# A change to a kernel

A Trainium2 kernel in raw Bass. Each change is traced through the code before it is run; then its result is given, and at the end why.

## The inputs

From the reference program:

~~~python
kernel_name = 'mk_gnn_resnorm_d2_gnn_r16_7bb477'
~~~

The reference program's inputs, by name, type and shape:

~~~text
x: float32 [625, 512]
src: int32 [10000]
dst: int32 [10000]
edge_attr_128: float32 [10000, 128]
edge_type_2: int32 [10000]
L0_gnn_W1: float32 [512, 640]
L0_gnn_b1: float32 [512]
L0_gnn_W2: float32 [512, 512]
L0_gnn_b2: float32 [512]
L0_gnn_W_ih: float32 [1536, 512]
L0_gnn_W_hh: float32 [1536, 512]
L0_gnn_b_ih: float32 [1536]
L0_gnn_b_hh: float32 [1536]
L0_gnn_gamma: float32 [512]
L0_gnn_beta: float32 [512]
L0_gnn_run_mean: float32 [512]
L0_gnn_run_var: float32 [512]
L1_gnn_basis1: float32 [30, 512, 512]
L1_gnn_att1: float32 [2, 30]
L1_gnn_gate_w1: float32 [2, 512, 1]
L1_gnn_root1: float32 [512, 512]
L1_gnn_bias1: float32 [512]
L1_gnn_basis2: float32 [30, 512, 512]
L1_gnn_att2: float32 [2, 30]
L1_gnn_gate_w2: float32 [2, 512, 1]
L1_gnn_root2: float32 [512, 512]
L1_gnn_bias2: float32 [512]
~~~

## The kernel

This version passes the check below. Parts that the changes do not touch are left out, as marked.

~~~python
from contextlib import ExitStack
import numpy as np
import concourse.bass as bass
from concourse import mybir
from concourse.alu_op_type import AluOpType as ALU
ACT = mybir.ActivationFunctionType
AX = mybir.AxisListType
F32 = mybir.dt.float32
F32R = mybir.dt.float32r
F16 = mybir.dt.float16
BF16 = mybir.dt.bfloat16
I32 = mybir.dt.int32
P = 128
N = 625
NT = 5
NP = NT * P
E = 10000
ET = 80
H = 512
KT = H // P
ED = 128
BASES = 30
REL = 2
UNIT = 4
UNITS = ET // UNIT
BEFORE = NT + UNITS + 1
EA_BANKS = (5, 7, 6, 6)
EARLY = 3
WIN = 32
WINS = NP // WIN
FOLD = P // WIN
# ... lines 32 to 40 left out
BLK = 8
OVER = BASES - GROUP
ROWS = 8
CONSTS = 4
WT = H // (BLK * ROWS)
HALF = NP // 2
RN = REL * NP
EXACT = 4096
PACK = 8
GPACK = 128
BN_EPS = 1e-5
LN_EPS = 1e-5
# ... lines 53 to 93 stand in the diff
class Jobs:
    def __init__(self):
        self.list = plan_jobs()
        self.at = {name: n for n, (name, _) in enumerate(self.list)}
        self.drains = {}
        count = {"A": 0, "V": 0}
# ... lines 100 to 106 stand in the diff
def gnn_kernel(nc, t):
    jobs = Jobs()
    ctx = ExitStack()
    with ctx:
        def sb(name, shape, dt=F32):
            return ctx.enter_context(nc.sbuf_tensor(name, shape, dt))
        def sem(name):
            return ctx.enter_context(nc.semaphore(name))
# ... lines 115 to 121 stand in the diff
        CT_r = sb("CT_r", [P, NT, RN], F32R)
        basis = sb("basis", [P, SLOTS, QTR, 2, H])
        with nc.sbuf_tensor("R", [P, NT * H], F32) as R:
            pass
        xT_lo = sb("xT_lo", [P, KT, NP], F32R)
        with nc.sbuf_tensor("RT", [P, KT, NP], F32) as RT:
            pass
        xT_hi = sb("xT_hi", [P, KT, NP], F32R)
# ... lines 130 to 136 stand in the diff
        with (nc.sbuf_tensor("x_kept", [P, 4608], F32),
              nc.sbuf_tensor("rhi", [P, 2, UNIT, H], F32R) as rhi,
              nc.sbuf_tensor("rlo", [P, 2, UNIT, H], F32R) as rlo,
              nc.sbuf_tensor("oh", [P, 2, UNIT, P], F32R) as oh):
            pass
# ... lines 142 to 155 stand in the diff
        etyp = sb("etyp", [P, ET], I32)
        dstf = sb("dstf", [P, ET])
# ... lines 158 to 172 left out
        sprow = sb("sprow", [1, 2, ET])
        uspan = sb("uspan", [1, 3, UNITS])
# ... lines 175 to 193 stand in the diff
        spread = x1[0:GROUP, 2, 2 * P:3 * P]
        sel = sb("sel", [P, 2, 4, 32])
        gate = sb("gate", [P, 2, 2 * NT])
# ... lines 197 to 200 left out
        ps = ctx.enter_context(nc.psum_tensor("ps", [P, 8, 512], F32))
# ... lines 202 to 211 left out
        win_cnt = X[:, 14304:14304 + WINS]
        fold = X[:, 14160:14160 + WIN]
# ... lines 214 to 223 stand in the diff
        span_in = sem("span_in")
        const_in = sem("const_in")
# ... lines 226 to 228 left out
        x_in = sem("x_in")
        w1b_in = sem("w1b_in")
        rows_in = sem("rows_in")
# ... lines 232 to 238 stand in the diff
        root_in = sem("root_in")
        root_hi_ready = sem("root_hi_ready")
        root_ready = sem("root_ready")
        gate_in = [sem("gate_in0"), sem("gate_in1")]
        gate_sums = sem("gate_sums")
        gates_ready = sem("gates_ready")
        w_hi_in = sem("w_hi_in")
# ... lines 246 to 249 left out
        dve_step = sem("dve_step")
# ... lines 251 to 261 left out
        fold_ready = sem("fold_ready")
# ... lines 263 to 275 left out
        lo_ready = sem("lo_ready")
        oh_ready = sem("oh_ready")
# ... lines 278 to 284 stand in the diff
        bank_full = sem("bank_full")
        drained = {"A": sem("act_drained"), "V": sem("dve_drained")}
        basis_used = sem("basis_used")
        n_ready = sem("n_ready")
        x1_sum = sem("x1_sum")
        sd_ready = sem("sd_ready")
        x1_ready = sem("x1_ready")
        early_full = sem("early_full")
        early_drained = sem("early_drained")
        upper_ready = sem("upper_ready")
        flag_ready = sem("flag_ready")
        ct_rounded = sem("ct_rounded")
        out_ready = sem("out_ready")
        def drained_by(eng, name):
            e, n = jobs.drains[name]
            eng.wait_ge(drained[e], n)
        def full(eng, name):
            eng.wait_ge(bank_full, jobs.at[name] + 1)
# ... lines 303 to 329 left out
        def _(sp):
# ... lines 331 to 334 left out
            for a, b in ((halves[:], t["halves"]), (bias_raw, t["bias"]), (picks_raw, t["picks"])):
                sp.dma_start(a, b).then_inc(bias_in, 16)
            for group in range(2):
                one_each = t["att"].rearrange("(b c) l r -> b c (l r)", c=QTR)
                sp.dma_start(att_rows[:, group], one_each[group * OVER:group * OVER + GROUP, 0]
                             ).then_inc(att_in, 16)
# ... lines 341 to 347 stand in the diff
                    sp.dma_start(gate_rows[layer][r], src.broadcast_to([P, KT, P])).then_inc(gate_in[layer], 16)
            def store_sources(n):
                sp.wait_ge(u_drained, n + 1)
                sp.dma_start(t["u"][n * P:(n + 1) * P, :], u_sb[:, n]).then_inc(u_out, 16)
# ... lines 352 to 372 left out
            sp.wait_ge(early_full, EARLY)
            for half in range(SLOTS):
                rows_of_half = basis_rows(0, EARLY, half).rearrange("p (g n) -> p g n", g=4)
                slot = basis[:, half].rearrange("p g s o -> p g (s o)")
# ... lines 377 to 386 stand in the diff
                    _, layer, tile = name
                    for _ in range(2):
# ... lines 389 to 401 stand in the diff
                if name == ("out", 0, NT - 1):
                    full(sp, name)
                    sp.dma_start(W2T[:], t["root"][1]).then_inc(root_in, 16)
            for n in range(NT):
                sp.wait_ge(out_ready, n + 1)
                sp.dma_start(t["out"][n * P:(n + 1) * P, :], h1[:, n]).then_inc(y_out, 16)
# ... lines 408 to 410 left out
        def _(pool):
# ... lines 412 to 419 left out
            def load_w(layer, r, part, into, done):
                src = t["w"][layer].rearrange("w (g r k c s) h o -> r k c h (w g) s o", g=4, r=REL, k=KT, c=2)
# ... lines 422 to 433 stand in the diff
            for r in (1, 0):
                load_w(1, r, 0, w_hi, w_hi_in)
                load_w(1, r, 1, w_lo, w_lo_in[r])
        @block.scalar
        def _(act):
# ... lines 439 to 453 left out
            for w in range(WINS):
# ... lines 455 to 462 left out
                if w == 2:
                    act.wait_ge(att_ready, 1)
                    for layer in range(2):
                        for r in range(REL):
                            for group in range(2):
                                for s in range(2):
                                    last = nc.scalar.activation(
# ... lines 470 to 475 stand in the diff
                        nc.scalar.copy(early_ev[i][:, 0], ps[:, 3 + i % 2]).then_inc(upper_ready, 1)
                    if w == min(EARLY_AT[i] + 4, WINS - 1):
                        act.wait_ge(early_drained, i + 1)
                        act.dma_start(t["w"][0][i], early_ev[i][:].bitcast(F32)).then_inc(w_out, 16)
            for u in range(UNITS):
                act.wait_ge(sums_done, u + 1)
# ... lines 482 to 516 stand in the diff
                        for n in range(NT):
# ... lines 518 to 544 stand in the diff
                    nc.scalar.activation(gate[:, 1, 2 * m:2 * m + 2], gate[:, 1, 2 * m:2 * m + 2],
                                         ACT.Sigmoid).then_inc(gates_ready, 1)
                if name in (("M", 0, 1, 0), ("M", 1, NT - 1, 1)):
                    act.wait_ge(root_in, 16 * (name[1] + 1))
# ... lines 549 to 557 stand in the diff
        def _(dve):
            steps = [0]
            def step(ins):
                steps[0] += 1
                ins.then_inc(dve_step, 1)
                dve.wait_ge(dve_step, steps[0])
# ... lines 564 to 630 left out
            for w in range(WINS):
# ... lines 632 to 642 left out
                if w == 1:
                    dve.wait_ge(span_row, 1)
                    dve.tensor_reduce(maskc[:], ident[:].rearrange("p (b c) -> p c b", c=BLK), AX.X, ALU.add)
# ... lines 646 to 651 stand in the diff
                                                   in1=bias_raw, op0=ALU.mult, op1=ALU.add).then_inc(bias_ready, 1)
                for i in range(EARLY):
# ... lines 654 to 687 left out
            def unit(u, bounds):
# ... lines 689 to 696 left out
                with dve.If(end > first + 1):
                    with dve.Fori(first + 1, end) as j:
                        dve.wait_ge(next_free, j + before + (UNITS - u + 1))
                        one_hots(oh_next[:], u, j).then_inc(next_ready, 1)
                if u < UNITS - 1:
                    add_rows(u + 1, range(UNIT - 1))
# ... lines 703 to 713 stand in the diff
                dve.bn_aggr(mv[:, 0], stat[:, 0]).then_inc(x1_sum, 1)
                dve.wait_ge(sd_ready, turn + 1)
# ... lines 716 to 741 stand in the diff
                dve.nop().then_inc(gate_sums, 1)
            for name, e in jobs.list:
                kind = name[0]
                bank = ps[:, jobs.bank(name)]
# ... lines 746 to 770 stand in the diff
                    elif kind == "xT":
                        cols = slice(name[2] * P, (name[2] + 1) * P)
                        dve.wait_ge(upper_ready, jobs.upper[name])
                        ins = dve.tensor_tensor(xT_lo[:, :, cols], bank.rearrange("p (k n) -> p k n", k=KT),
                                                xT_hi[:, :, cols].bitcast(F32), ALU.subtract)
# ... lines 776 to 782 stand in the diff
                if kind == "out" and name[1] == 0:
                    drained_by(dve, name)
                    gate_products(1, name[2])
                if name in (("M", 0, 1, 0), ("M", 1, NT - 1, 1)):
                    dve.wait_ge(root_hi_ready, name[1] + 1)
# ... lines 788 to 805 stand in the diff
        @block.tensor
        def _(pe):
            pe.nop().then_inc(ea_done, 2 * UNIT)
            pe.nop().then_inc(sums_done, 2)
            pe.nop().then_inc(extra_free, GPACK + 1)
            pe.nop().then_inc(next_free, BEFORE + 1)
# ... lines 812 to 842 left out
            def compose(bank, layer, tile, groups=(0, 1)):
                for group in groups:
                    c = 2 * (layer * WT + tile) + group
                    pe.wait_ge(basis_in[c % SLOTS], 16 * (c // SLOTS + 1 + 3 * (c >= SLOTS * EARLY)))
                    for s2 in range(2):
                        s = 2 * group + s2
                        for g in range(4):
                            mm = pe.matmul(bank[32 * g:32 * g + 32], sel[:, layer, s],
                                           basis[:, c % SLOTS, g, s2], start=(s == 0), stop=(s == 3),
                                           tile_position=(0, 32 * g))
                    if group == 0:
                        mm.then_inc(basis_used, 1)
                return mm
# ... lines 856 to 946 left out
            bounds = windows(pe, UNITS - 1)
# ... lines 948 to 955 stand in the diff
                    mm = pe.matmul(bank, a[:, k, m * P:(m + 1) * P], w[:, k], start=(start and i == 0),
                                   stop=(stop and i == len(terms) - 1))
                return mm
            for n, (name, _) in enumerate(jobs.list):
# ... lines 960 to 963 left out
                if n >= 8:
                    drained_by(pe, jobs.list[n - 8][0])
                if name == ("M", 0, 0, 0):
                    pe.wait_ge(flag_ready, 1)
                    many = pe.value_load(flag[0:1, 0:1], min_val=0, max_val=1)
                if kind == "RT":
                    pe.wait_ge(r_drained, name[1] + 1)
# ... lines 971 to 1013 stand in the diff
                elif kind == "xT":
                    _, layer, m = name
                    if layer == 0:
                        pe.wait_ge(x1_ready, m + 1)
# ... lines 1018 to 1030 left out
                elif kind == "out":
# ... lines 1032 to 1037 left out
                    def sources(counts, dt):
                        for q in range(NT * REL):
                            n, r = q // REL, q % REL
                            if m == 0:
                                drained_by(pe, ("M", layer, n, r))
# ... lines 1043 to 1049 stand in the diff
                    with pe.If(many > 0):
                        sources(CT, F32)
                    continue
                mm.then_inc(bank_full, 1)
# ... lines 1054 to 1066 left out
    for part in range(3):
# ... lines 1068 to 1074 left out
        "picks": np.stack([np.ones((P, P), f32), np.tile((np.arange(P)[:, None] % 4 > 1).astype(f32), (1, P))], axis=1),
# ... lines 1076 to 1082 left out
        "xT": k_tiles(x.T),
# ... lines 1084 to 1086 left out
        "W2T": k_tiles(a["L0_gnn_W2"].T),
        "WihT": k_tiles(a["L0_gnn_W_ih"].T),
        "WhhT": k_tiles(a["L0_gnn_W_hh"].T),
# ... lines 1090 to 1102 left out
        "iota": np.tile(np.arange(RN, dtype=np.float16), (P, 1)),
# ... lines 1104 to 1107 left out
    ins = {f"in_{k}": np.ascontiguousarray(v) for k, v in arrays.items()}
# ... lines 1109 to 1121 left out
~~~

## The check

Each version is built for the chip and then run in the instruction-level simulator with its race detector on. The run must end, and the outputs must be finite and agree with the reference within bounds. A version can fail by a data race, a semaphore race, a deadlock, NaN or inf, wrong values, a read of memory that it has not written, or a refusal by the build. The simulator fills memory that was never written with NaN and refuses most reads of bytes that still belong to an earlier tile. The race detector takes semaphore waits and drains, with what follows from them, as order. Queue order serves between TensorE's matmuls and transposes, except in the row-tile case below; on another engine it does not order a compute instruction's write after an earlier compute instruction's read, whatever the distance. It also counts as data races, when nothing orders them, two engines on one PSUM bank and 32-partition quadrant, reads included; two matmuls from different row tiles of one tiling mode into one bank and quadrant; and two Pool instructions in which different Q7 cores both read or both write the same 16 partitions, the cores being counted from each operand's start partition. A wait on an engine's compute instruction covers its earlier compute instructions. Most reads of SBUF or PSUM bytes last written under another tensor's name are refused, padding included.

## Change 1, to the kernel above

~~~diff
--- before.py
+++ after.py
@@ -53,41 +53,49 @@
 W_AFTER_M = ((1, 1), (1, 4), (0, 3))
 SLOTS = 2
 GATHERS = 2 * UNIT
+PARTS = (("WihT", 0), ("WhhT", 0), ("WhhT", 2), ("WihT", 2), ("WihT", 1), ("WhhT", 1))
 def plan_jobs():
-    jobs = [(("RT", n), "AV"[n % 2]) for n in range(NT)]
-    jobs += [(("cnt", 0), "V"), (("cnt", 1), "V")]
-    jobs += [(("agg", o, h), "AV"[h]) for o in range(KT) for h in range(2)]
-    composed = [(("w", layer, tile), "V") for layer in range(2) for tile in range(WT)]
-    for _ in range(EARLY):
-        composed.pop(0)
-    jobs.insert(0, composed.pop(0))
+    composed = [("w", layer, tile) for layer in range(2) for tile in range(WT)][EARLY:]
+    jobs = []
+    def compose():
+        if composed:
+            jobs.append((composed.pop(0), "V"))
+    compose()
+    jobs += [(("RT", n), "V") for n in range(NT)]
+    jobs += [(("agg", o, h), "V") for o in range(KT) for h in range(2)]
+    compose()
     for n in range(NT):
         jobs.append((("r", n), "A"))
-        if n < NT - 1:
-            jobs.append(composed.pop(0))
+        if n in (1, 3):
+            compose()
+    for n in range(NT):
+        jobs.append((("hn", n), "V"))
+        if n == 0:
+            compose()
+    for n in range(NT):
+        jobs.append((("in", n), "V"))
+        if n in (0, 3):
+            compose()
+    for n in range(NT):
         jobs.append((("z", n), "A"))
-        if n == NT - 1:
-            jobs.append(composed.pop(0))
-        jobs.append((("hn", n), "V"))
-        if n < NT - 1:
-            jobs.append(composed.pop(0))
-        jobs.append((("in", n), "V"))
-    jobs += [(("xT", 0, n), "V") for n in range(NT - 2)]
+        if n in (1, 3):
+            compose()
+        if n >= 2:
+            jobs.append((("xT", 0, n - 2), "V"))
     for layer in range(2):
         for r in (1, 0):
             for n in range(NT):
                 if (layer, r, n) == (0, 1, NT - 2):
                     jobs += [(("xT", 0, n), "V"), (("xT", 0, n + 1), "V")]
                 jobs.append((("M", layer, n, r), "V"))
-                if layer == 0 and (r, n) in W_AFTER_M and composed:
-                    jobs.append(composed.pop(0))
+                if layer == 0 and (r, n) in W_AFTER_M:
+                    compose()
         for n in range(NT):
             jobs.append((("out", layer, n), "AV"[layer]))
             if layer == 0:
                 if n >= 1:
                     jobs.append((("xT", 1, n - 1), "V"))
-                if composed:
-                    jobs.append(composed.pop(0))
+                compose()
         if layer == 0:
             jobs.append((("xT", 1, NT - 1), "V"))
     return jobs
@@ -100,7 +108,7 @@
         for name, e in self.list:
             count[e] += 1
             self.drains[name] = (e, count[e])
-        split = [name for name, _ in self.list if name[0] in ("w", "xT", "M")]
+        split = [name for name, _ in self.list if name[0] in ("w", "RT", "agg", "xT", "M")]
         self.upper = {name: n + 1 + EARLY for n, name in enumerate(split)}
     def bank(self, name):
         return (self.at[name] + 7) % 8
@@ -115,7 +123,10 @@
         x_sb = sb("x_sb", [P, NT, H])
         with nc.sbuf_tensor("xT", [P, KT, NP], F32) as xT:
             pass
-        root_hi = sb("root_hi", [P, KT * NP], F32R)[:, 0:KT * H].rearrange("p (k n) -> p k n", k=KT)
+        xT_low = sb("xT_low", [P, KT, NP], F32R)
+        root_hi = xT_low[:].rearrange("p k n -> p (k n)")[:, 0:KT * H].rearrange("p (k n) -> p k n", k=KT)
+        with nc.sbuf_tensor("RT_lo", [P, KT, NP], F32R) as RT_lo:
+            pass
         x1 = sb("x1", [P, NT, H])
         with nc.sbuf_tensor("CT", [P, NT, RN], F32) as CT:
             pass
@@ -130,7 +141,9 @@
         with nc.sbuf_tensor("W2T", [P, KT, H], F32) as W2T:
             pass
         root_lo = sb("root_lo", [P, KT, H], F32R)
-        bn = sb("bn", [P, 2, H])
+        with nc.sbuf_tensor("bn", [P, 2, H], F32) as bn:
+            pass
+        bn_r = sb("bn_r", [P, 2, H], F32R)
         ev = sb("ev", [P, 2, H], F32R)
         with nc.sbuf_tensor("X", [P, 14 * 1024], F32) as X:
             pass
@@ -142,14 +155,18 @@
         with (nc.sbuf_tensor("x_low", [P, 3072], F32),
               nc.sbuf_tensor("oh_next", [P, UNIT, P], F32R) as oh_next):
             pass
-        Mhi = sb("Mhi", [P, NT, REL, H], F32R)
-        Mlo = sb("Mlo", [P, NT, REL, H], F32R)
-        w_lo = sb("w_lo", [P, REL, KT, H], F32R)
+        Xr = sb("Xr", [P, 14 * 1024], F32R)
+        Mhi, Mlo = ([Xr[:, at:at + REL * H].rearrange("p (r n) -> p r n", r=REL) for at in places]
+                    for places in ((0, 1024, 2048, 3072, 12288), (4096, 5120, 6144, 7168, 13312)))
+        w_lo = Xr[:, 8192:12288].rearrange("p (r k n) -> p r k n", r=REL, k=KT)
         with nc.sbuf_tensor("bn_rows", [P, KT, H], F32) as bn_rows:
             pass
         w_hi = sb("w_hi", [P, REL, KT, H], F32R)
         work = X[:, 12032:14032]
-        iota = sb("iota", [P, RN], F16)
+        W2_hi = w_hi[:, 1]
+        with nc.sbuf_tensor("iota", [P, RN], F16) as iota:
+            pass
+        iota_r = sb("iota_r", [P, RN // 2], F32R)
         ident = sb("ident", [P, P])
         esrc = sb("esrc", [P, ET], I32)
         edst = sb("edst", [P, ET], I32)
@@ -175,19 +192,20 @@
         winf = sb("winf", [1, UNITS + 1])
         winp = sb("winp", [1, 2, UNITS])
         wins = sb("wins", [1, UNITS], I32)
-        flagf = sb("flagf", [1, 1])
+        flagf = sb("flagf", [1, 2])
         flag = sb("flag", [1, 1], I32)
-        rows = bn[0:1, 0]
-        gate_rows = [[RT[:, :, (NT - 2 + r) * P:(NT - 1 + r) * P] for r in range(REL)],
-                     [bn[:, r].rearrange("p (k n) -> p k n", k=KT) for r in range(REL)]]
-        dump = iota[:].bitcast(F32)[:, 0:H].rearrange("p (k n) -> p k n", k=KT)
+        rows = bn[0:4, 0]
+        b2 = bn_r[0:4, 1]
+        gate_rows = [[rows_of[:, r].rearrange("p (k n) -> p k n", k=KT) for r in range(REL)] for rows_of in (W2T, bn)]
+        dump = [part.rearrange("p (k n) -> p k n", k=KT) for part in (W2T[:, 3], iota[:].bitcast(F32)[:, 0:H])]
         bias = sb("bias", [P, 2, H], F32R)
         bias_raw = x1[:, 0:2]
         picks = sb("picks", [P, 2, P], F32R)
         picks_raw = x1[:, 2, 0:2 * P].rearrange("p (q n) -> p q n", q=2)
         halves = sb("halves", [P, 2])
         zer = RT[:, 0, 0:H // 2].bitcast(BF16)
-        cntrow = iota[0:1, :].bitcast(F32)
+        cnt = iota_r[0:4, :]
+        cnt_rest = X[0:4, 13824:13824 + HALF]
         maskc = sb("maskc", [P, BLK])
         att_rows = x1[0:GROUP, 2, 3 * P:3 * P + 4 * REL].rearrange("p (g x) -> p g x", g=2)
         att = sb("att", [P, 2, 2, REL])
@@ -214,10 +232,17 @@
         early_ev = [ev, xT_lo[:].rearrange("p k n -> p (k n)")[:, 0:2 * H].rearrange("p (q n) -> p q n", q=2),
                     xT_lo[:].rearrange("p k n -> p (k n)")[:, 2 * H:4 * H].rearrange("p (q n) -> p q n", q=2)]
         drowf = X[0:ET, 14032:14160]
-        WihT = X[:, 0:6144].rearrange("p (k n) -> p k n", k=KT)
-        WhhT = X[:, 6144:12288].rearrange("p (k n) -> p k n", k=KT)
-        gru = W2T
-        aggT = R[:, :].rearrange("p (k n) -> p k n", k=KT)
+        def k_rows(at):
+            return at.rearrange("p (k n) -> p k n", k=KT)
+        part_at = (0, 4096, 8192, None, 0, 4096)
+        part_raw = [bn_rows[:] if at is None else k_rows(X[:, at:at + KT * H]) for at in part_at]
+        part_lo = [w_hi[:, 0] if at is None else k_rows(Xr[:, at:at + KT * H]) for at in part_at]
+        part_hi = [w_hi[:, 1] if at is None else k_rows(Xr[:, at + KT * H:at + 2 * KT * H]) for at in part_at]
+        zed, spare = W2T[:, 2], W2T[:, 3]
+        agg_hi = [xT_lo[:, k] for k in range(KT)]
+        agg_lo = [Xr[:, 12288 + k * NP:12288 + (k + 1) * NP] for k in range(KT - 1)] + [iota_r[:]]
+        x_hi = [xT_hi[:, k] for k in range(KT)]
+        x_lo = [xT_low[:, k] for k in range(KT)]
         R_v = R[:, :].rearrange("p (m n) -> p m n", m=NT)
         h1 = x_sb
         idx_in = sem("idx_in")
@@ -232,7 +257,18 @@
         w2_in = sem("w2_in")
         bias_in = sem("bias_in")
         bias_ready = sem("bias_ready")
-        gru_in = sem("gru_in")
+        b2_parts = sem("b2_parts")
+        b2_ready = sem("b2_ready")
+        w2_hi_ready = sem("w2_hi_ready")
+        w2_ready = sem("w2_ready")
+        cnt_full = sem("cnt_full")
+        cnt_ready = sem("cnt_ready")
+        part_in = [sem(f"part_in{i}") for i in range(len(PARTS))]
+        part_hi_ready = sem("part_hi_ready")
+        part_ready = sem("part_ready")
+        x_hi_ready = sem("x_hi_ready")
+        x_lo_ready = sem("x_lo_ready")
+        bn_ready = sem("bn_ready")
         ea_in = [sem(f"ea_in{i}") for i in range(2)]
         gat_in = [sem(f"gat_in{i}") for i in range(GATHERS)]
         basis_in = [sem(f"basis_in{i}") for i in range(SLOTS)]
@@ -278,7 +314,6 @@
         next_ready = sem("next_ready")
         next_free = sem("next_free")
         sums_done = sem("sums_done")
-        r_acc = sem("r_acc")
         var_ready = sem("var_ready")
         std_ready = sem("std_ready")
         r_drained = sem("r_drained")
@@ -341,7 +376,7 @@
             for c in range(SLOTS):
                 load_basis(sp, c)
             sp.dma_start(W1bT, t["W1bT"]).then_inc(w1b_in, 16)
-            sp.dma_start(rows, t["rows"]).then_inc(rows_in, 16)
+            sp.dma_start(rows, t["rows"].broadcast_to([4, H])).then_inc(rows_in, 16)
             def load_gate_rows(layer):
                 for r in range(REL):
                     src = t["gw"][layer][:, r].rearrange("a (k n) -> a k n", k=KT)
@@ -377,10 +412,9 @@
                 for g in range(4):
                     load_attributes(plain + 4 * half + g)
                     sp.dma_start(slot[:, g], rows_of_half[:, g]).then_inc(basis_in[half], 16)
-            sp.wait_ge(r_drained, NT)
-            sp.dma_start(WihT, t["WihT"]).then_inc(gru_in, 16)
-            sp.dma_start(WhhT, t["WhhT"]).then_inc(gru_in, 16)
-            sp.dma_start(x_sb[:], t["x"]).then_inc(x_in, 16)
+            def load_part(i):
+                which, q = PARTS[i]
+                sp.dma_start(part_raw[i], t[which][:, :, q * H:(q + 1) * H]).then_inc(part_in[i], 16)
             nb = SLOTS * (EARLY + 1)
             for name, _ in jobs.list:
                 if name[0] == "w":
@@ -389,13 +423,25 @@
                         if nb < 2 * WT * 2:
                             load_basis(sp, nb)
                             nb += 1
+                    if (layer, tile) == (0, EARLY):
+                        sp.wait_ge(r_drained, NT)
+                        for i in range(3):
+                            load_part(i)
+                        sp.dma_start(x_sb[:], t["x"]).then_inc(x_in, 16)
                     drained_by(sp, name)
                     sp.dma_start(t["w"][layer][tile], ev[:].bitcast(F32)).then_inc(w_out, 16)
                 if name == ("agg", KT - 1, 1):
                     full(sp, name)
                     load_gate_rows(0)
-                if name == ("in", NT - 1):
-                    sp.wait_ge(x1_ready, NT)
+                if name == ("r", 0):
+                    sp.wait_ge(bn_ready, 1)
+                    load_part(3)
+                if name == ("r", NT - 1):
+                    full(sp, name)
+                    load_part(4)
+                    load_part(5)
+                if name == ("z", NT - 1):
+                    sp.wait_ge(gate_sums, NT)
                     load_gate_rows(1)
                 if name == ("M", 0, NT - 1, 1):
                     sp.dma_start(W2T[:], t["root"][0]).then_inc(root_in, 16)
@@ -422,12 +468,14 @@
                 for k in range(KT):
                     for c in range(2):
                         nc.gpsimd.dma_start(into[64 * c:64 * c + 64, r, k], src[r, k, c, part]).then_inc(done, 16)
+            pool.wait_ge(w2_hi_ready, KT)
+            nc.gpsimd.tensor_tensor(root_lo[:], W2T[:], W2_hi.bitcast(F32), ALU.subtract).then_inc(w2_ready, 1)
             pool.wait_ge(w_out, 16 * WT)
-            pool.wait_ge(x1_sum, 1)
-            for r in range(REL):
-                load_w(0, r, 0, w_hi, w_hi_in)
+            full(pool, ("hn", NT - 1))
             load_w(0, 1, 1, w_lo, w_lo_in[1])
             full(pool, ("in", NT - 1))
+            for r in (1, 0):
+                load_w(0, r, 0, w_hi, w_hi_in)
             load_w(0, 0, 1, w_lo, w_lo_in[0])
             pool.wait_ge(w_out, 2 * 16 * WT)
             full(pool, ("M", 0, NT - 1, 0))
@@ -470,6 +518,11 @@
                                         sel[:, layer, 2 * group + s, 16 * r + s:16 * r + 16:2], maskc[:], ACT.Copy,
                                         scale=att[:, group, layer, r:r + 1])
                     last.then_inc(sel_ready, 1)
+                if w == 14:
+                    act.wait_ge(rows_in, 16)
+                    nc.scalar.copy(b2, rows).then_inc(b2_parts, 1)
+                    act.wait_ge(b2_parts, 1)
+                    nc.scalar.activation(rows, rows, ACT.Copy, scale=halves[0:4, 0:1]).then_inc(b2_parts, 1)
                 for i in range(EARLY):
                     if w == EARLY_AT[i] + 1:
                         act.wait_ge(early_full, i + 1)
@@ -482,35 +535,41 @@
                 for s in range(UNIT):
                     act.wait_ge(pre_ready, u * UNIT + s + 5)
                     nc.scalar.activation(rhi[:, u % 2, s], pre[:, s], ACT.Relu).then_inc(hi_ready, 1)
+                if UNITS - 8 <= u < UNITS - 8 + KT:
+                    k = u - (UNITS - 8)
+                    act.wait_ge(w2_in, 16)
+                    nc.scalar.copy(W2_hi[:, k], W2T[:, k]).then_inc(w2_hi_ready, 1)
             act.wait_ge(w_out, 16 * EARLY)
             for n in range(NT):
-                act.wait_ge(r_acc, 1)
+                act.wait_ge(sums_done, UNITS + 2)
                 nc.scalar.copy(R_v[:, n], ps[:, n]).then_inc(r_drained, 1)
             def deviation(turn):
                 act.wait_ge(x1_sum, turn + 1)
                 nc.scalar.activation(sd[:, 0, 0:1], mv[:, 0, 1:2], ACT.Sqrt,
                                      bias=epst[:, 0:1]).then_inc(sd_ready, 1)
+            def split_part(i):
+                act.wait_ge(part_in[i], 16)
+                nc.scalar.copy(part_hi[i], part_raw[i]).then_inc(part_hi_ready, 1)
+            def open_gate(m):
+                act.wait_ge(gate_sums, m + 1)
+                nc.scalar.activation(gate[:, 0, 2 * m:2 * m + 2], gate[:, 0, 2 * m:2 * m + 2],
+                                     ACT.Sigmoid).then_inc(gates_ready, 1)
             nw = EARLY
             for name, e in jobs.list:
                 kind = name[0]
                 bank = ps[:, jobs.bank(name)]
                 if e == "A":
                     full(act, name)
-                    if kind == "RT":
-                        ins = nc.scalar.copy(RT[:, :, name[1] * P:(name[1] + 1) * P],
-                                             bank.rearrange("p (k n) -> p k n", k=KT))
-                    elif kind == "agg":
-                        ins = nc.scalar.copy(aggT[:, name[1], 0:HALF], bank[:, 0:HALF])
-                    elif kind in "rz":
+                    if kind == "r":
+                        ins = nc.scalar.activation(x1[:, name[1]], bank, ACT.Sigmoid)
+                    elif kind == "z":
                         if name[1] >= 1:
                             act.wait_ge(x1_sum, name[1])
-                        ins = nc.scalar.activation(gru[:, "rz".index(kind)], bank, ACT.Sigmoid)
+                        ins = nc.scalar.activation(zed, bank, ACT.Sigmoid)
                     elif kind == "out":
                         ins = nc.scalar.activation(h1[:, name[2]], bank, ACT.Relu)
                     ins.then_inc(drained["A"], 1)
-                if name == ("agg", KT - 1, 1):
-                    act.wait_ge(var_ready, 1)
-                    nc.scalar.activation(bn[:, 0], bn[:, 1], ACT.Sqrt).then_inc(std_ready, 1)
+                if name == ("hn", 1):
                     act.wait_ge(flag_ready, 1)
                     many = act.value_load(flag[0:1, 0:1], min_val=0, max_val=1)
                     with act.If(many < 1):
@@ -518,27 +577,55 @@
                             nc.scalar.copy(CT_r[:, n], CT[:, n]).then_inc(ct_rounded, 1)
                     with act.If(many > 0):
                         act.nop().then_inc(ct_rounded, NT)
-                if kind in ("w", "xT", "M"):
+                if kind in ("w", "RT", "agg", "xT", "M"):
                     full(act, name)
                     if kind == "w":
                         act.wait_ge(w_out, 16 * nw)
                         nw += 1
                         ins = nc.scalar.copy(ev[:, 0], bank)
+                    elif kind == "RT":
+                        ins = nc.scalar.copy(xT_hi[:, :, name[1] * P:(name[1] + 1) * P],
+                                             bank.rearrange("p (k n) -> p k n", k=KT))
+                    elif kind == "agg":
+                        _, o, h = name
+                        ins = nc.scalar.copy(agg_hi[o][:, h * HALF:(h + 1) * HALF], bank[:, 0:HALF])
                     elif kind == "xT":
                         ins = nc.scalar.copy(xT_hi[:, :, name[2] * P:(name[2] + 1) * P],
                                              bank.rearrange("p (k n) -> p k n", k=KT))
                     else:
                         _, layer, m, r = name
-                        act.wait_ge(gates_ready, 1 if layer == 0 else m + 2)
+                        act.wait_ge(gates_ready, layer * NT + m + 1)
                         if layer == 1:
                             full(act, ("out", 0, NT - 1))
-                        ins = nc.scalar.activation(Mhi[:, m, r], bank, ACT.Copy,
+                        ins = nc.scalar.activation(Mhi[m][:, r], bank, ACT.Copy,
                                                    scale=gate[:, layer, 2 * m + r:2 * m + r + 1])
                     ins.then_inc(upper_ready, 1)
+                if name == ("agg", KT - 2, 0):
+                    split_part(0)
+                if name == ("agg", KT - 1, 0):
+                    split_part(1)
+                if name == ("agg", KT - 1, 1):
+                    for m in range(NT):
+                        cols = slice(m * P, (m + 1) * P)
+                        nc.scalar.copy(xT_hi[:, :, cols], xT[:, :, cols]).then_inc(x_hi_ready, 1)
+                    act.wait_ge(var_ready, 1)
+                    nc.scalar.activation(bn[:, 0], bn[:, 1], ACT.Sqrt).then_inc(std_ready, 1)
+                if name == ("r", 1):
+                    split_part(2)
+                if name == ("r", NT - 1):
+                    split_part(3)
+                if name == ("in", 0):
+                    split_part(4)
+                if name == ("in", 2):
+                    split_part(5)
+                if kind == "z":
+                    if name[1] >= 1:
+                        open_gate(name[1] - 1)
+                    if name[1] < NT - 1:
+                        deviation(name[1])
                 if name == ("xT", 0, NT - 3):
                     deviation(NT - 1)
-                    act.wait_ge(gate_sums, NT)
-                    nc.scalar.activation(gate[:, 0], gate[:, 0], ACT.Sigmoid).then_inc(gates_ready, 1)
+                    open_gate(NT - 1)
                 if kind == "xT" and name[1] == 1:
                     m = name[2]
                     act.wait_ge(gate_sums, NT + m + 1)
@@ -549,9 +636,7 @@
                     nc.scalar.copy(root_hi, W2T[:]).then_inc(root_hi_ready, 1)
                 if kind == "in":
                     drained_by(act, name)
-                    nc.scalar.activation(gru[:, 3], gru[:, 2], ACT.Tanh).then_inc(n_ready, 1)
-                    if name[1] < NT - 1:
-                        deviation(name[1])
+                    nc.scalar.activation(x1[:, name[1]], x1[:, name[1]], ACT.Tanh).then_inc(n_ready, 1)
                 if kind == "out" and name[1] == 1:
                     deviation(NT + name[2])
         @block.vector
@@ -646,6 +731,10 @@
                     dve.tensor_copy(sprow[:, 0:2], ps[0:1, 4, 0:2 * ET].rearrange("p (q t) -> p q t", q=2))
                     step(dve.tensor_copy(att[:].rearrange("p g l r -> p (g l r)"), ps[:, 4, 256:256 + 4 * REL]))
                     dve.memset(att[0:(2 * GROUP - BASES) * BLK, 1], 0.0).then_inc(att_ready, 1)
+                if w == 16:
+                    dve.wait_ge(b2_parts, 2)
+                    nc.vector.scalar_tensor_tensor(out=b2, in0=b2.bitcast(F32), scalar=halves[0:4, 1:2],
+                                                   in1=rows, op0=ALU.mult, op1=ALU.add).then_inc(b2_ready, 1)
                 if w == 2:
                     dve.wait_ge(bias_parts, 2)
                     nc.vector.scalar_tensor_tensor(out=bias[:], in0=bias[:].bitcast(F32), scalar=halves[:, 1:2],
@@ -703,11 +792,26 @@
                 return ahead
             add_rows(0, range(UNIT - 1))
             drain_early(EARLY - 1)
+            dve.tensor_reduce(fold, ident[:].rearrange("p (q d) -> p d q", q=FOLD), AX.X, ALU.add
+                              ).then_inc(fold_ready, 1)
             bounds = windows(dve, 0)
             for u in range(UNITS):
                 bounds = unit(u, bounds)
-            dve.tensor_reduce(fold, ident[:].rearrange("p (q d) -> p d q", q=FOLD), AX.X, ALU.add
-                              ).then_inc(fold_ready, 1)
+            dve.wait_ge(cnt_full, 1)
+            halves_of = [(ps[0:4, 6 - q, 0:HALF], cnt[:, q * HALF:(q + 1) * HALF]) for q in range(2)]
+            for q, (raw, into) in enumerate(halves_of):
+                dve.tensor_reduce(flagf[:, q:q + 1], raw[0:1], AX.X, ALU.max)
+                step(dve.tensor_copy(into, raw))
+            for q, (raw, into) in enumerate(halves_of):
+                if q:
+                    dve.wait_ge(cnt_ready, q)
+                step(nc.vector.scalar_tensor_tensor(out=cnt_rest, in0=into.bitcast(F32), scalar=-2.0, in1=raw,
+                                                    op0=ALU.mult, op1=ALU.add))
+                nc.vector.scalar_tensor_tensor(out=into, in0=cnt_rest, scalar=picks[0:4, 1, 0:1].bitcast(F32),
+                                               in1=into.bitcast(F32), op0=ALU.mult, op1=ALU.add
+                                               ).then_inc(cnt_ready, 1)
+            dve.tensor_scalar(flag[:], flagf[:, 0:1], flagf[:, 1:2], float(EXACT), ALU.max, ALU.is_gt
+                              ).then_inc(flag_ready, 1)
             def layer_norm(rows_in, rows_out, turn, done):
                 dve_bn = dve.bn_stats(stat[:, 0], rows_in)
                 step(dve_bn)
@@ -716,26 +820,32 @@
                 step(dve.reciprocal(sd[:, 0, 1:2], sd[:, 0, 0:1]))
                 dve.tensor_scalar(rows_out, rows_in, mv[:, 0, 0:1], sd[:, 0, 1:2], ALU.subtract,
                                   ALU.mult).then_inc(done, 1)
+            def split_part(i):
+                dve.wait_ge(part_hi_ready, i + 1)
+                dve.tensor_tensor(part_lo[i], part_raw[i], part_hi[i].bitcast(F32), ALU.subtract
+                                  ).then_inc(part_ready, 1)
+            def mix(n):
+                drained_by(dve, ("in", n))
+                dve.wait_ge(x_in, 16)
+                dve.wait_ge(n_ready, n + 1)
+                dve.tensor_tensor(spare, x_sb[:, n], bn[:, 0], ALU.mult)
+                nc.vector.scalar_tensor_tensor(out=x_sb[:, n], in0=x_sb[:, n], scalar=2.0, in1=bn[:, 1],
+                                               op0=ALU.mult, op1=ALU.add)
+                step(dve.tensor_tensor(x1[:, n], x1[:, n], bn[:, 0], ALU.mult))
+                dve.tensor_tensor(x_sb[:, n], x_sb[:, n], x1[:, n], ALU.add)
+                step(dve.tensor_tensor(x1[:, n], spare, x1[:, n], ALU.subtract))
             def update(n):
-                drained_by(dve, ("in", n))
-                dve.wait_ge(n_ready, n + 1)
                 drained_by(dve, ("z", n))
-                dve.wait_ge(x_in, 16)
-                step(dve.tensor_tensor(gru[:, 2], x_sb[:, n], gru[:, 3], ALU.subtract))
-                step(dve.tensor_tensor(gru[:, 2], gru[:, 1], gru[:, 2], ALU.mult))
-                step(dve.tensor_tensor(gru[:, 3], gru[:, 2], gru[:, 3], ALU.add))
-                step(dve.tensor_tensor(gru[:, 2], gru[:, 3], bn[:, 0], ALU.mult))
-                step(dve.tensor_tensor(gru[:, 2], gru[:, 2], bn[:, 1], ALU.add))
-                step(nc.vector.scalar_tensor_tensor(out=gru[:, 3], in0=x_sb[:, n], scalar=2.0,
-                                                    in1=gru[:, 2], op0=ALU.mult, op1=ALU.add))
-                layer_norm(gru[:, 3], x1[:, n], n, x1_ready)
+                step(dve.tensor_tensor(x1[:, n], zed, x1[:, n], ALU.mult))
+                step(dve.tensor_tensor(x1[:, n], x1[:, n], x_sb[:, n], ALU.add))
+                layer_norm(x1[:, n], x1[:, n], n, x1_ready)
                 dve.wait_ge(x1_ready, n + 1)
                 gate_products(0, n)
             def gate_products(layer, m):
                 dve.wait_ge(gate_in[layer], 16 * REL)
                 for r in range(REL):
                     last = nc.vector.scalar_tensor_tensor(
-                        out=dump, in0=(x1, h1)[layer][:, m].rearrange("p (k n) -> p k n", k=KT),
+                        out=dump[layer], in0=(x1, h1)[layer][:, m].rearrange("p (k n) -> p k n", k=KT),
                         scalar=1.0, in1=gate_rows[layer][r], op0=ALU.mult,
                         op1=ALU.mult, accum_out=gate[:, layer, 2 * m + r:2 * m + r + 1])
                     step(last)
@@ -746,25 +856,28 @@
                 if e == "V":
                     full(dve, name)
                     if kind == "RT":
-                        ins = dve.tensor_copy(RT[:, :, name[1] * P:(name[1] + 1) * P],
-                                              bank.rearrange("p (k n) -> p k n", k=KT))
-                    elif kind == "cnt":
-                        a, b = ((0, 3), (3, NT))[name[1]]
-                        ins = dve.tensor_copy(cntrow[0:1, a * P:b * P], bank[0:1, 0:(b - a) * P])
+                        cols = slice(name[1] * P, (name[1] + 1) * P)
+                        dve.wait_ge(upper_ready, jobs.upper[name])
+                        ins = dve.tensor_tensor(RT_lo[:, :, cols], bank.rearrange("p (k n) -> p k n", k=KT),
+                                                xT_hi[:, :, cols].bitcast(F32), ALU.subtract)
                     elif kind == "agg":
-                        ins = dve.tensor_copy(aggT[:, name[1], HALF:NP], bank[:, 0:HALF])
+                        _, o, h = name
+                        cols = slice(h * HALF, (h + 1) * HALF)
+                        dve.wait_ge(upper_ready, jobs.upper[name])
+                        ins = dve.tensor_tensor(agg_lo[o][:, cols], bank[:, 0:HALF],
+                                                agg_hi[o][:, cols].bitcast(F32), ALU.subtract)
                     elif kind == "hn":
                         drained_by(dve, ("r", name[1]))
-                        ins = dve.tensor_tensor(gru[:, 2], bank, gru[:, 0], ALU.mult)
+                        ins = dve.tensor_tensor(x1[:, name[1]], bank, x1[:, name[1]], ALU.mult)
                     elif kind == "in":
                         drained_by(dve, ("hn", name[1]))
-                        ins = dve.tensor_tensor(gru[:, 2], bank, gru[:, 2], ALU.add)
+                        ins = dve.tensor_tensor(x1[:, name[1]], bank, x1[:, name[1]], ALU.add)
                     elif kind == "M":
                         _, layer, m, r = name
                         dve.wait_ge(upper_ready, jobs.upper[name])
                         ins = nc.vector.scalar_tensor_tensor(
-                            out=Mlo[:, m, r], in0=bank, scalar=gate[:, layer, 2 * m + r:2 * m + r + 1],
-                            in1=Mhi[:, m, r].bitcast(F32), op0=ALU.mult, op1=ALU.subtract)
+                            out=Mlo[m][:, r], in0=bank, scalar=gate[:, layer, 2 * m + r:2 * m + r + 1],
+                            in1=Mhi[m][:, r].bitcast(F32), op0=ALU.mult, op1=ALU.subtract)
                     elif kind == "w":
                         dve.wait_ge(upper_ready, jobs.upper[name])
                         ins = dve.tensor_tensor(ev[:, 1], bank, ev[:, 0].bitcast(F32), ALU.subtract)
@@ -776,7 +889,23 @@
                     elif kind == "out":
                         ins = dve.tensor_tensor(h1[:, name[2]], bank, x1[:, name[2]], ALU.add)
                     ins.then_inc(drained["V"], 1)
-                if kind == "in" and name[1] < NT - 1:
+                if name == ("agg", KT - 2, 0):
+                    split_part(0)
+                if name == ("agg", KT - 1, 0):
+                    split_part(1)
+                if name == ("r", 1):
+                    split_part(2)
+                if name == ("r", NT - 1):
+                    split_part(3)
+                if kind == "in" and name[1] >= 1:
+                    mix(name[1] - 1)
+                if name == ("in", 0):
+                    split_part(4)
+                if name == ("in", 2):
+                    split_part(5)
+                if name == ("z", 0):
+                    mix(NT - 1)
+                if kind == "z" and name[1] < NT - 1:
                     update(name[1])
                 if name == ("xT", 0, NT - 3):
                     update(NT - 1)
@@ -788,18 +917,20 @@
                     dve.tensor_tensor(root_lo[:], W2T[:], root_hi.bitcast(F32), ALU.subtract
                                       ).then_inc(root_ready, 1)
                 if name == ("agg", KT - 1, 1):
+                    for m in range(NT):
+                        cols = slice(m * P, (m + 1) * P)
+                        dve.wait_ge(x_hi_ready, m + 1)
+                        dve.tensor_tensor(xT_low[:, :, cols], xT[:, :, cols], xT_hi[:, :, cols].bitcast(F32),
+                                          ALU.subtract).then_inc(x_lo_ready, 1)
                     dve.wait_ge(const_in, 16 * CONSTS)
-                    step(dve.tensor_scalar(bn[:, 1], bn_rows[:, 3], BN_EPS, None, ALU.add))
-                    dve.nop().then_inc(var_ready, 1)
+                    dve.tensor_scalar(bn[:, 1], bn_rows[:, 3], BN_EPS, None, ALU.add).then_inc(var_ready, 1)
+                if name == ("r", 0):
                     dve.wait_ge(std_ready, 1)
                     step(dve.reciprocal(bn[:, 1], bn[:, 0]))
                     step(dve.tensor_tensor(bn[:, 0], bn[:, 1], bn_rows[:, 0], ALU.mult))
                     step(dve.tensor_tensor(bn[:, 1], bn[:, 0], bn_rows[:, 2], ALU.mult))
-                    step(dve.tensor_tensor(bn[:, 1], bn_rows[:, 1], bn[:, 1], ALU.subtract))
-                if name == ("cnt", 1):
-                    drained_by(dve, name)
-                    step(dve.tensor_reduce(flagf[:], cntrow[0:1, 0:NP], AX.X, ALU.max))
-                    dve.tensor_scalar(flag[:], flagf[:], float(EXACT), None, ALU.is_gt).then_inc(flag_ready, 1)
+                    dve.tensor_tensor(bn[:, 1], bn_rows[:, 1], bn[:, 1], ALU.subtract).then_inc(bn_ready, 1)
+                    dve.wait_ge(bn_ready, 1)
                 if kind == "out" and name[1] == 1:
                     drained_by(dve, name)
                     layer_norm(h1[:, name[2]], h1[:, name[2]], NT + name[2], out_ready)
@@ -948,8 +1079,13 @@
             name = jobs.list[0][0]
             pe.wait_ge(pre_ready, ET + 4)
             compose(ps[:, jobs.bank(name)], name[1], name[2]).then_inc(bank_full, 1)
+            pe.wait_ge(fold_ready, 1)
+            for w in range(WINS):
+                q, d = w // (WINS // 2), w % (WINS // 2)
+                mm = pe.matmul(ps[0:4, 6 - q, d * WIN:(d + 1) * WIN], win_cnt[:, w:w + 1].broadcast_to([P, 4]), fold,
+                               start=True, stop=True)
+            mm.then_inc(cnt_full, 1)
             sums(UNITS - 1, bounds)
-            pe.matmul(ps[:, 6, 0:64], zer[:, 0:P], zer[:, 0:64], start=True, stop=True).then_inc(r_acc, 1)
             def products(bank, m, hi, lo, start=True, stop=False):
                 terms = [(a, w, k) for a, w in ((xT_hi, hi), (xT_hi, lo), (xT_lo, hi)) for k in range(KT)]
                 for i, (a, w, k) in enumerate(terms):
@@ -971,43 +1107,41 @@
                     for k in range(KT):
                         mm = pe.transpose(bank[:, k * P:(k + 1) * P], R_v[:, name[1], k * P:(k + 1) * P],
                                           ident[:])
-                elif kind == "cnt":
-                    pe.wait_ge(fold_ready, 1)
-                    a, b = ((0, 3 * FOLD), (3 * FOLD, WINS))[name[1]]
-                    for w in range(a, b):
-                        mm = pe.matmul(bank[0:1, (w - a) * WIN:(w - a + 1) * WIN], win_cnt[:, w:w + 1], fold,
-                                       start=True, stop=True)
                 elif kind == "agg":
                     _, o, h = name
                     if (o, h) == (0, 0):
                         for q in range(NT):
                             drained_by(pe, ("RT", q))
-                        drained_by(pe, ("cnt", 1))
-                        pe.wait_ge(rows_in, 16)
-                        pe.wait_ge(w2_in, 16)
+                        pe.wait_ge(cnt_ready, 2)
+                        pe.wait_ge(b2_ready, 1)
+                        pe.wait_ge(w2_ready, 1)
                     cols = slice(h * HALF, (h + 1) * HALF)
-                    pe.matmul(bank[:, 0:HALF], rows[0:1, o * P:(o + 1) * P], cntrow[0:1, cols],
-                              start=True, stop=False)
-                    for k in range(KT):
-                        mm = pe.matmul(bank[:, 0:HALF], W2T[:, k, o * P:(o + 1) * P], RT[:, k, cols],
-                                       start=False, stop=(k == KT - 1))
+                    pe.matmul(bank[:, 0:HALF], b2[:, o * P:(o + 1) * P], cnt[:, cols], start=True, stop=False)
+                    terms = [(a, w, k) for a, w in ((xT_hi, W2_hi), (RT_lo, W2_hi), (xT_hi, root_lo)) for k in range(KT)]
+                    for i, (a, w, k) in enumerate(terms):
+                        mm = pe.matmul(bank[:, 0:HALF], w[:, k, o * P:(o + 1) * P], a[:, k, cols],
+                                       start=False, stop=(i == len(terms) - 1))
                 elif kind in ("r", "z", "hn", "in"):
                     m = name[1]
-                    if kind == "r" and m == 0:
-                        pe.wait_ge(gru_in, 32)
-                        drained_by(pe, ("agg", KT - 1, 0))
-                        drained_by(pe, ("agg", KT - 1, 1))
+                    if kind == "r" and m in (0, 2):
+                        drained_by(pe, ("agg", KT - 1, m // 2))
                     q = {"r": 0, "z": 1, "hn": 2, "in": 2}[kind]
-                    cols = slice(q * H, (q + 1) * H)
                     if kind == "hn":
                         add_bias(bank, 0, q, pick=1)
                     else:
                         add_bias(bank, 0, q, 4 if kind in "rz" else 2)
-                    parts = [(aggT, WihT)] * (kind != "hn") + [(xT, WhhT)] * (kind != "in")
-                    for i, (a, w) in enumerate(parts):
-                        for k in range(KT):
-                            mm = pe.matmul(bank, a[:, k, m * P:(m + 1) * P], w[:, k, cols], start=False,
-                                           stop=(i == len(parts) - 1 and k == KT - 1))
+                    parts = {"r": (0, 1), "hn": (2,), "in": (3,), "z": (4, 5)}[kind]
+                    for i in parts:
+                        if m == 0:
+                            pe.wait_ge(part_ready, i + 1)
+                        if i == 1:
+                            pe.wait_ge(x_lo_ready, m + 1)
+                        hi, lo = (agg_hi, agg_lo) if PARTS[i][0] == "WihT" else (x_hi, x_lo)
+                        terms = [(a, w, k) for a, w in ((hi, part_hi[i]), (hi, part_lo[i]), (lo, part_hi[i]))
+                                 for k in range(KT)]
+                        for j, (a, w, k) in enumerate(terms):
+                            mm = pe.matmul(bank, a[k][:, m * P:(m + 1) * P], w[:, k], start=False,
+                                           stop=(i == parts[-1] and j == len(terms) - 1))
                 elif kind == "w":
                     _, layer, tile = name
                     mm = compose(bank, layer, tile)
@@ -1043,7 +1177,7 @@
                             for half in (Mhi, Mlo):
                                 last = q == NT * REL - 1 and half is Mlo
                                 mm = pe.matmul(bank, counts[:, n, r * NP + m * P:r * NP + (m + 1) * P],
-                                               half[:, n, r].bitcast(dt), start=False, stop=last)
+                                               half[n][:, r].bitcast(dt), start=False, stop=last)
                         mm.then_inc(bank_full, 1)
                     with pe.If(many < 1):
                         sources(CT_r, F32R)
~~~

### Trace

Step 1. Hunks in the diff's order.
- `plan_jobs`: new order; `cnt` jobs gone, RT and agg all "V".
- `split` gains RT and agg, so `upper` is renumbered.
- Space: `xT_low` aliases `xT`, `RT_lo` aliases `x1`, `bn_r` aliases `bn`, `Xr` aliases `X` and carries Mhi, Mlo, w_lo, `iota_r` aliases `iota`, `W2_hi` is `w_hi[:, 1]`.
- Names: `rows`/`b2` on 4 partitions, `cnt`, `cnt_rest`, `dump`, six weight parts, `zed`, `spare`, agg/x high and low lists.
- Semaphores: `gru_in`, `r_acc` out; b2, w2, cnt, part, x, bn ones in.
- SP: part loads, gate rows moved. Pool: `root_lo`, w loads reordered.
- ACT: b2 halves, W2_hi, part highs, x highs, per-tile gates.
- DVE: early fold, counts split, `mix`/`update`, part lows, x lows.
- PE: count matmuls into banks 6 and 5, three-term products.

Step 2. Job list. WT = 8 and EARLY = 3 leave 13 composed tiles. Indices: w 0, RT 1–5, agg 6–13, w 14, r0 15, r1 16, w 17, r2 18, r3 19, w 20, r4 21, hn 22–27 with w at 23, in 28–34 with w at 29 and 33, z0 35, z1 36, w 37, z2 38, xT0 39, z3 40, w 41, xT1 42, z4 43, xT2 44. That places 9 tiles; three more follow M jobs and one follows out 0: 13. The eighth layer-0 tile is job 23, before hn4, so Pool's `w_out, 16 * WT` can be met.

Step 3. Sizes. `Xr` has 14336 columns, against 5120 + 5120 + 4096 = 14336 for the three tensors it replaces. `iota_r` is 640 × 4 = 2560 bytes, as is `iota` at 1280 × 2. `RT_lo` has 2560 columns, as `x1`. Growth is small.

Step 4. Do the count matmuls disturb a live bank? They write `ps[0:4, 6 - q, ...]`, 10 × 32 = 320 columns, banks 6 and 5. Job 0 holds bank 7 and R holds banks 0–4. Jobs 6 and 7 next use banks 5 and 6, and agg (0,0) has `pe.wait_ge(cnt_ready, 2)`, so DVE has finished reading. The split leaves hi, hi, lo, lo in cnt and hi, lo, hi, lo in b2, if `halves` is as for bias. `cnt_rest` is rewritten for q = 1 only after `dve.wait_ge(cnt_ready, q)`.

Step 5. Can the first count copy overtake a read of `iota`? `step(dve.tensor_copy(into, raw))` writes `iota_r[0:4, 0:320]` after `cnt_full`, which PE signals before `sums(UNITS - 1, bounds)`. Whether unit 19's one-hots read `iota`, and which waits follow them, lies in left-out lines. Open, not decided.

Step 6. cnt against `agg_lo[3]`, both in `iota_r`. The drain of agg (3,0) writes columns 0:320, whose last reader is that job's own first matmul; agg (3,1) reads 320:640, overwritten only after its `full`. No overlap remains.

Step 7. Parts. Part 0: raw X[0:2048], hi Xr[2048:4096], lo written over raw after `part_hi_ready`. SP loads parts 0–2 after `r_drained, NT`, itself behind `sums_done, UNITS + 2`; the initial 2 plus 20 units make 22. Where `sums` increments is left out. Part 3 goes into `bn_rows` after `bn_ready`, with hi over W2_hi, which agg has finished with. Parts 4 and 5 wait for `full(sp, ("r", NT - 1))`, past the last use of parts 0 and 1. Pool fills w_lo[1] (10240:12288, part 2 hi) after hn4 and w_hi after in4. These orders hold.

Step 8. x highs. ACT rewrites xT_hi after full of agg (3,1); DVE subtracts per tile after `x_hi_ready`; PE waits `x_lo_ready, m + 1` in part 1. xT(0,0) overwrites columns 0:128 only after z0, and z3 reads columns 384:512. r at m = 0 uses columns below 320, and m = 2 waits for the second agg half.

Step 9. z chain, deadlock question. DVE at z0 runs mix(4), then update(0), which waits for `sd_ready` 1; ACT at z0 runs `deviation(0)`. ACT at z1 opens gate 0 after `gate_sums` 1. The middle turn z2 is the same, with xT0 following. At z4 ACT opens gate 3; turn 4's deviation comes after xT2. SP at z4 waits for `gate_sums` 5, and nothing needed for it remains with SP. No cycle.

Step 10. `mix(n)`, trip n = 0, run at ("in", 1). It waits for in0's drain, `x_in` and `n_ready` 1. Then:
`dve.tensor_tensor(spare, x_sb[:, n], bn[:, 0], ALU.mult)` reads x_sb[:, 0].
`nc.vector.scalar_tensor_tensor(out=x_sb[:, n], in0=x_sb[:, n], scalar=2.0, ...)` writes x_sb[:, 0].
What orders this write after the first instruction's read? Neither line is wrapped in `step`, and the first increments nothing. The next wait is inside `step(dve.tensor_tensor(x1[:, n], x1[:, n], bn[:, 0], ALU.mult))`, after both. The order is Vector queue order alone, which the check does not accept for a write after an earlier read. The Trainium skill's VectorE page also warns that the drain between operations is no fence, though it measures read-after-write.

Step 11. The same function repeats the shape. `dve.tensor_tensor(x_sb[:, n], x_sb[:, n], x1[:, n], ALU.add)` reads x1[:, n], and the next line, `step(dve.tensor_tensor(x1[:, n], spare, x1[:, n], ALU.subtract))`, writes x1[:, n]. Its step waits after the write. The middle trip n = 2 and the last n = 4 (at z0) are identical, so the pair occurs on every schedule. The removed `update` had a step on each of these lines.

Step 12. Arithmetic of mix and update: 2x + b + na + z(xa − na) equals the old 2x + a(n + z(x − n)) + b. In queue order the values would be right, so the fault is one of ordering only.

Step 13. Remaining places. `dump[0]` shares W2T[:, 3] with `spare`, and update(0) follows mix(4), whose last line is stepped. `zed` is rewritten only after `x1_sum`. W2T is reloaded for root[0] after SP's `gate_sums` wait. Those close.

Step 14. Weighing. The write of `x_sb[:, n]` behind an unfenced read, and that of `x1[:, n]` after it, are certain on every schedule; the iota question of step 5 is only possible and would fall in the same class. Nothing found earlier stops the build or hangs the run. The forecast is a data race reported in `mix`.

Verdict before the run: it fails with a data race (chance of passing: 6 in 100).

### Result

The version passed the check.

## Why change 1 passed

A near version failed with a data race:

~~~text
PsumBankConflict: PSUM bank conflict (core 0): DVE READ(ps) and the earlier PE WRITE(ps) both use PSUM bank 5, partitions 0-31, and nothing orders them: the earlier instruction is PE instruction #547 and engine DVE is only synchronized with PE instructions through #537.
Prior Instruction I-8617 :  PE Matmult out=[dt.float32@ps_set+3008:[[4096, 128], [1, 64]]] in=[dt.bfloat16@RT_set:[[5120, 128], [1, 64]], dt.bfloat16@RT_set:[[5120, 128], [1, 128]]] start_tensor_calc=True stop_tensor_calc=True tile_size=(128, 128) tile_position=(0, 0)  update:S[r_acc]++1
[cut]
~~~

From that version to this one:

~~~diff
--- before.py
+++ after.py
@@ -315,5 +315,4 @@
         next_free = sem("next_free")
         sums_done = sem("sums_done")
-        r_acc = sem("r_acc")
         var_ready = sem("var_ready")
         std_ready = sem("std_ready")
@@ -543,5 +542,5 @@
             act.wait_ge(w_out, 16 * EARLY)
             for n in range(NT):
-                act.wait_ge(r_acc, 1)
+                act.wait_ge(sums_done, UNITS + 2)
                 nc.scalar.copy(R_v[:, n], ps[:, n]).then_inc(r_drained, 1)
             def deviation(turn):
@@ -804,5 +803,7 @@
                 dve.tensor_reduce(flagf[:, q:q + 1], raw[0:1], AX.X, ALU.max)
                 step(dve.tensor_copy(into, raw))
-            for raw, into in halves_of:
+            for q, (raw, into) in enumerate(halves_of):
+                if q:
+                    dve.wait_ge(cnt_ready, q)
                 step(nc.vector.scalar_tensor_tensor(out=cnt_rest, in0=into.bitcast(F32), scalar=-2.0, in1=raw,
                                                     op0=ALU.mult, op1=ALU.add))
@@ -1086,5 +1087,4 @@
             mm.then_inc(cnt_full, 1)
             sums(UNITS - 1, bounds)
-            pe.matmul(ps[:, 5, H - 64:H], zer[:, 0:P], zer[:, 0:64], start=True, stop=True).then_inc(r_acc, 1)
             def products(bank, m, hi, lo, start=True, stop=False):
                 terms = [(a, w, k) for a, w in ((xT_hi, hi), (xT_hi, lo), (xT_lo, hi)) for k in range(KT)]
~~~

The place most likely to break is the count reduction moved ahead of the jobs. PE writes 320 columns each in banks 6 and 5 and signals `cnt_full`; DVE then reads both banks while PE goes on. No later PE write may touch them until DVE is done. Here PE's next output is `sums(UNITS - 1, bounds)`, then RT jobs 1 to 5 in banks 0 to 4. Jobs 6 and 7 take banks 5 and 6, and agg (0, 0) first does `pe.wait_ge(cnt_ready, 2)`.

The near version kept `pe.matmul(ps[:, 5, H - 64:H], ...)` after the sums. Offset 3008 in the message is 5 × 512 + 448, that very output, with `r_acc` on it. DVE was synchronized only through #537, consistent with `cnt_full`. Disjoint columns do not help: the message and the PSUM page go by bank and 32-partition quadrant. This version drops the matmul, and ACT waits on `sums_done` at `UNITS + 2`, that is 22, instead.

In the kernel before the change the same dummy matmul wrote bank 6, but DVE read the counts only in later `cnt` jobs, behind `full`.

The added `cnt_ready` wait orders reuse of `cnt_rest`; the near run does not show whether it was needed.

The trace in hindsight. Step 10 set the forecast, with step 11 repeating it: `dve.tensor_tensor(spare, x_sb[:, n], bn[:, 0], ALU.mult)` followed by the in-place write of `x_sb[:, n]`. The quoted lines are as described, and no printed wait stands between them. The passing version still has both pairs, and the run reported neither. So "certain on every schedule" was false as a forecast of the checker, although the check's wording on a write after an earlier read points the other way. The printed material does not show why the pairs are accepted, and the pass settles nothing about them on a chip. The VectorE page's measured stale reads are reads after writes, as step 10 itself admitted, so they did not carry the finding. Step 11 also misdescribes the removed `update`: its own arithmetic lines were each stepped, but it contained neither of these lines and never wrote `x_sb`.

Step 4 closed the PSUM jobs correctly but passed over the removed `pe.matmul(ps[:, 6, 0:64], zer[:, 0:P], ...)`. Kept there, it would have written bank 6 beside the new DVE reads. The deleted line beside `mm.then_inc(cnt_full, 1)` shows this. The job indices and the bank numbers recount correctly.

To carry over. When a PSUM reduction is moved ahead so that another engine reads its banks while TensorE continues, check every later TensorE write, marker matmuls included, by bank and quadrant up to the wait that ends the reads.
